# A change to a kernel

A Trainium2 kernel in raw Bass for eight cores. Each change is traced through the code before it is run; then its result is given, and at the end why.

## The inputs

From the reference program:

~~~python
kernel_name = 'mk_recurrent_d2_jaxref_1024_1cded3'
~~~

The reference program's inputs, by name, type and shape, before any split over the cores:

~~~text
L0_attn_x: float32 [8, 2048, 1024]
L0_attn_Wq: float32 [16, 64, 1024]
L0_attn_bq: float32 [16, 64]
L0_attn_Wk: float32 [16, 64, 1024]
L0_attn_bk: float32 [16, 64]
L0_attn_Wv: float32 [16, 64, 1024]
L0_attn_bv: float32 [16, 64]
L0_ffn_w_gate: float32 [2816, 1024]
L0_ffn_w_up: float32 [2816, 1024]
L0_ffn_w_down: float32 [1024, 2816]
L1_attn_norm_w: float32 [1024]
L1_attn_A_w: float32 [1024, 1024]
L1_attn_A_b: float32 [1024]
L1_attn_B_w: float32 [1024, 1024]
L1_attn_C_w: float32 [1024, 1024]
L1_attn_D_w: float32 [1024, 1024]
L1_attn_out_w: float32 [1024, 1024]
L1_attn_out_b: float32 [1024]
L1_ffn_norm_weight: float32 [1024]
L1_ffn_gate_w: float32 [8, 1024]
L1_ffn_w1: float32 [8, 2048, 1024]
L1_ffn_b1: float32 [8, 2048]
L1_ffn_w2: float32 [8, 1024, 2048]
L1_ffn_b2: float32 [8, 1024]
~~~

## The kernel

This version passes the check below. Parts that the changes do not touch are left out, as marked.

~~~python
import numpy as np
import ml_dtypes
import concourse.bass as bass
import concourse.mybir as mybir
from concourse.bass_types import AP
from concourse.bass_utils import run_bass_kernel_spmd
F32 = mybir.dt.float32
BF16 = mybir.dt.bfloat16
I32 = mybir.dt.int32
U16 = mybir.dt.uint16
AF = mybir.ActivationFunctionType
ALU = mybir.AluOpType
AX = mybir.AxisListType
B, S, D = 8, 2048, 1024
NT = S // 128
ND = D // 128
H, HD = 16, 64
NP = H // 2
FFN_I = 2816
MOE_H = 2048
NE = 8
class _NullInst:
    def then_inc(self, *a, **k):
        return self
class _NullEng:
    def __getattr__(self, name):
        def f(*a, **k):
            return _NullInst()
        return f
class Ctr:
    def __init__(self, handle):
        self.h = handle
        self.v = 0
    def bump(self, n=1):
        self.v += n
        return self.v
class Prog:
    def __init__(self, which, eng, sems):
        null = _NullEng()
        self.which = which
        self.te = eng if which == "tensor" else null
        self.ve = eng if which == "vector" else null
        self.se = eng if which == "scalar" else null
        self.gp = eng if which == "gpsimd" else null
        self.sy = eng if which == "sync" else null
        self.eng = eng
        for name, h in sems.items():
            setattr(self, name, Ctr(h))
        for g, n in SEM_GROUPS.items():
            setattr(self, g, [getattr(self, f"{g}{i}") for i in range(n)])
def run_block(nc, sems, narrative):
    with nc.Block() as block:
        @block.sync
        def _(e):
            narrative(Prog("sync", e, sems))
        @block.gpsimd
        def _(e):
            narrative(Prog("gpsimd", e, sems))
        @block.tensor
        def _(e):
            narrative(Prog("tensor", e, sems))
        @block.vector
        def _(e):
            narrative(Prog("vector", e, sems))
        @block.scalar
        def _(e):
            narrative(Prog("scalar", e, sems))
def alloc_sems(nc, names):
    return {n: nc.semaphore(n).__enter__() for n in names}
SEM_NAMES = ["sx0", "sx1", "sw0", "sw1", "sw2", "sw3", "gw0", "gw1", "gw2",
             "gw3", "gpd", "sac", "sb2", "ted", "ved", "sed", "std0", "std1",
             "stx0", "stx1", "pod", "scs", "zfs", "tal"]
SEM_GROUPS = {"rings": 8, "wfs": 3, "xts": 8, "xrs": 3, "b2s": 2, "oss": 2, "gas": 4,
              "fin": 4, "xld": 4, "xtr": 4, "rowl": 3, "qbo": 3, "wqk": 2,
              "wvl": 1, "cst": 2, "sot": 2, "wdt": 1, "sld": 1, "xml": 1, "x1o": 1,
              "nwl": 1, "zst": 1, "tst": 1, "zld": 4, "wfl": 4, "owl": 2, "x2l": 4}
SEM_NAMES += [f"{g}{i}" for g, n in SEM_GROUPS.items() for i in range(n)]
class _NSWrap:
    def __init__(self, nc, pfx):
        self._nc = nc
        self._pfx = pfx
    def alloc_sbuf_tensor(self, name, shape, dtype, **kw):
        return self._nc.alloc_sbuf_tensor(self._pfx + name, shape, dtype, **kw)
    def alloc_sbuf_tensor_at(self, name, shape, dtype, **kw):
        return self._nc.alloc_sbuf_tensor_at(self._pfx + name, shape, dtype, **kw)
    def __getattr__(self, a):
        return getattr(self._nc, a)
def phase_barrier(p):
    ctrs = [getattr(p, n) for n in SEM_NAMES]
    for eng in (p.te, p.ve, p.se, p.gp, p.sy):
        for c in ctrs:
            if c.v > 0:
                eng.wait_ge(c.h, c.v)
def strided_ap(t, offset, dims):
    base = t[:].ap[0]
    return AP(t[:].tensor, t[:].offset + offset, [list(base)] + [list(d) for d in dims])
def done_by(inst, ctr, n=1):
    inst.then_inc(ctr.h, n)
    return (ctr, ctr.bump(n))
def after(eng, *tokens):
    for t in tokens:
        if t is not None:
            eng.wait_ge(t[0].h, t[1])
def make_shared(nc, base):
    at = [(base + 31) // 32 * 32]
    sh = {}
    for name, rows, cols, dtype, size in (
            ("ident", 128, 128, BF16, 2), ("identf", 128, 128, F32, 4),
            ("maskd", 128, 128, BF16, 2), ("ones", 128, 128, BF16, 2),
            ("tri", 128, 128, BF16, 2), ("bqs", 128, 8, F32, 4), ("bks", 128, 8, F32, 4),
            ("rs", 128, 8, F32, 4), ("bst", 128, 48, F32, 4), ("mv", 128, 2 * NT, F32, 4),
            ("rstd", 128, NT, F32, 4), ("c0", 128, NT, F32, 4), ("kon", 128, 8, F32, 4),
            ("bm", 128, 64, F32, 4), ("rc", 128, 64, F32, 4),
            ("mv1", 128, 2 * NT, F32, 4), ("rstd1", 128, NT, F32, 4),
            ("c01", 128, NT, F32, 4), ("rq", 128, NT, F32, 4), ("nn", 128, 8, F32, 4),
            ("cf", 128, 8, F32, 4), ("b1s", 128, 128, F32, 4), ("abs", 128, 8, F32, 4),
            ("nwa", 128, 8, F32, 4), ("nw2a", 128, 8, F32, 4),
            ("gwf", 128, ND * NE, F32, 4), ("gws", 128, ND * NE, BF16, 2),
            ("rcs", 128, 2 * NE, F32, 4), ("zcol", 128, 1, F32, 4),
            ("wt1", 128, NT, F32, 4), ("wt2", 128, NT, F32, 4), ("ps1", 128, NT, I32, 4),
            ("ps2", 128, NT, I32, 4), ("cnt", 128, 1, F32, 4), ("flag", 128, 1, I32, 4)):
        sh[name] = nc.alloc_sbuf_tensor_at("s_" + name, [rows, cols], dtype, offset=at[0])
        at[0] += (cols * size + 31) // 32 * 32
    wa = at[0]
    sh["zT"] = nc.alloc_sbuf_tensor_at("s_zT", [128, ND * S], BF16, offset=wa)
    return sh, wa
def make_l0(nc, dram, pq, sh, wa, pfx="a_"):
    x_h = dram["x"]
    s_h = dram["s0"]
    x1_h = dram["x1"]
    gu_h = dram["wgu"]
    wd_h = dram["wd_flat"]
    wp_h = dram["wd_pre"]
    wp_ = wp_h.ap()
    wd2 = AP(wp_.tensor, wp_.offset, [[FFN_I, D], [1, FFN_I]])
    KB = 1024
    def place(name, shape, dtype, off):
        return nc.alloc_sbuf_tensor_at(pfx + name, shape, dtype, offset=off)
    ident, identf, maskd, ones = sh["ident"], sh["identf"], sh["maskd"], sh["ones"]
    bqs, bks, rs, bst = sh["bqs"], sh["bks"], sh["rs"], sh["bst"]
    mv, rstd, c0, kon = sh["mv"], sh["rstd"], sh["c0"], sh["kon"]
    bm, rc = sh["bm"], sh["rc"]
    mv1, rstd1, c01, rq, nn, cf = (sh["mv1"], sh["rstd1"], sh["c01"], sh["rq"], sh["nn"],
                                   sh["cf"])
    xa = wa + 88 * KB
    ta = xa + 44 * KB
    wgu = place("wgu", [128, 45056], BF16, wa)
    xt = [place(f"xt{i}", [128, D], F32, wa + (48 + 4 * i) * KB) for i in range(4)]
    xnb = [place(f"xnb{i}", [128, D], BF16, wa + (64 + 2 * i) * KB) for i in range(4)]
    xnT = place("xnT", [128, ND * S], BF16, xa)
    wqk = [place(f"wqk{i}", [128, 2 * D], BF16, xa + (32 + 4 * i) * KB) for i in range(2)]
    wv = place("wv", [128, 2 * D], BF16, xa + 40 * KB)
    wdT = place("wdT", [128, 22 * D], BF16, xa)
    qT = [place(f"qT{i}", [128, S], BF16, ta + 4 * i * KB) for i in range(2)]
    kT = [place(f"kT{i}", [128, S], BF16, ta + (8 + 4 * i) * KB) for i in range(2)]
    vb = ta + 16 * KB
    vs = [place(f"vs{i}", [128, NT * 260], BF16, vb + 8320 * i) for i in range(2)]
    ea = vb + 2 * 8320
    ex = [place(f"ex{i}", [128, D], BF16, ea + 2 * i * KB) for i in range(3)]
    sT = place("sT", [65, D], F32, ea + 6 * KB)
    so = [place(f"so{i}", [128, 512], F32, ea + (10 + 2 * i) * KB) for i in range(2)]
    ua = ea + 14 * KB
    row = [place(f"row{i}", [128, D], F32, ua + 4 * i * KB) for i in range(3)]
    qb = [place(f"qb{i}", [128, D], BF16, ua + (12 + 2 * i) * KB) for i in range(3)]
    xqT = [place(f"xqT{i}", [128, D], BF16, ua + (18 + 2 * i) * KB) for i in range(2)]
    bvr = place("bvr", [1, D], BF16, ua + 20 * KB)
    assert ua + 24 * KB <= 229344, ua + 24 * KB
    hh = place("hh", [128, FFN_I], F32, ta)
    hqT = [place(f"hqT{i}", [128, FFN_I], BF16, ta + 11264 + 5632 * i) for i in range(2)]
    ma = ta + 2 * 11264
    gg = place("gg", [128, D], F32, ma)
    st = place("st", [128, D], F32, ma + 4 * KB)
    xm = place("xm", [128, D], F32, ma + 8 * KB)
    xr = place("xr", [128, D], F32, ma + 12 * KB)
    nw2b = place("nw2b", [128, D], F32, ma + 16 * KB)
    zb = place("zb", [128, D], BF16, ma + 20 * KB)
    tb = place("tb", [128, D], BF16, ma + 22 * KB)
    assert ma + 24 * KB <= ua + 64, (ma + 24 * KB, ua)
    SL = [(s * 512, min(512, FFN_I - s * 512)) for s in range(6)]
    UNITS = [("d", u, 0, 0) for u in range(22)]
    for s_, (h0_, hw_) in enumerate(SL):
        for r_ in range(hw_ // 128):
            UNITS += [("w", s_, 0, r_), ("w", s_, 1, r_)]
    UNITS.insert(len(UNITS) - 5, ("x", 0, 0, 0))
    NU = len(UNITS)
    def blocks(ap):
        return ap.rearrange("p (n w) -> p n w", w=16)
    def spread(ap):
        return AP(ap.tensor, ap.offset, [list(ap.ap[0]), list(ap.ap[1]), [0, 16]])
    def pair(t, off, stride, n, w):
        b = t[:]
        return AP(b.tensor, b.offset + off, [list(b.ap[0]), [stride, n], [1, w]])
    def narrative(p, layer1):
        V, A, T, G, Y = p.ve, p.se, p.te, p.gp, p.sy
        given = {}
        nxt = layer1(p, given)
        k_xl, k_xn, k_xT, k_xfree = {}, {}, {}, {}
        def load_x(i):
            after(Y, k_xn.get(i - 4))
            k_xl[i] = done_by(Y.dma_start(out=xt[i % 4][:],
                                          in_=x_h.ap()[i * 128:(i + 1) * 128, :]),
                              p.xld[i % 4], 16)
        for i in range(4):
            load_x(i)
        for t, h in ((identf, "ident"), (bqs, "bq_act"), (bks, "bk_act")):
            k_con = done_by(Y.dma_start(out=t[:], in_=dram[h].ap()), p.cst0, 16)
        k_wqk, k_wv = {}, {}
        def load_wqk(hp, free=None):
            after(G, free)
            k_wqk[hp] = done_by(G.dma_start(
                out=wqk[hp % 2][:], in_=dram["wqk_t"].ap()[hp]), p.wqk[hp % 2], 16)
        def load_wv(g, free=None):
            after(G, free)
            k_wv[g] = done_by(G.dma_start(out=wv[:], in_=dram["wv_t"].ap()[g]),
                              p.wvl0, 16)
# ... lines 216 to 226 left out
        def stats(i):
# ... lines 228 to 242 left out
            k = done_by(G.tensor_tensor(c_, c_, kon[:, 4:5], ALU.mult), p.pod)
            after(A, k, k_xT.get(i - 4))
            k_xn[i] = done_by(A.activation(xnb[i % 4][:], xt[i % 4][:], AF.Identity,
                                           bias=c_, scale=r_), p.sed)
            if i + 4 < NT:
                load_x(i + 4)
            after(Y, k_xn[i])
            k_xT[i] = done_by(Y.dma_start_transpose(
                out=xnT[:].rearrange("p (j s) -> p j s", j=ND)[:, :, i * 128:(i + 1) * 128],
                in_=xnb[i % 4][:]), p.xtr[i % 4], 16)
# ... lines 253 to 300 left out
        def weights():
            for u, (kind, s, gu, r) in enumerate(UNITS):
# ... lines 303 to 320 left out
                elif kind == "d":
                    k_qfree[n] = done_by(Y.dma_start(
                        out=wp_h.ap()[s * 128:(s + 1) * 128, :], in_=q[:]),
                        p.qbo[n % 3], 16)
                    k_wd.append(k_qfree[n])
                else:
                    h0, hw = SL[s]
                    if s == 3:
                        after(Y, *(k_xT[i] for i in range(NT - 4, NT)))
                    b0 = s * 8192 + gu * ND * hw
                    k_qfree[n] = done_by(Y.dma_start_transpose(
                        out=wgu[:, b0:b0 + ND * hw].rearrange("p (j c) -> p j c", j=ND)
                        [:, :, r * 128:(r + 1) * 128], in_=q[:]), p.qbo[n % 3], 16)
                    k_ws[s].append(k_qfree[n])
        k_misc = {}
        nm = [0]
        busy = [False]
        def misc():
            n = nm[0]
            nm[0] += 1
            return 6 + n % 2
# ... lines 342 to 344 left out
        def proj_qk(hp, qt, which):
# ... lines 346 to 348 left out
            if hp == 0:
                after(T, *(k_xT[i] for i in range(4 * qt, 4 * qt + 4)))
            for j in range(ND):
                inst = T.matmul(pq[b][:],
# ... lines 353 to 363 left out
            (k_q, k_k)[which][hp, qt] = k
            busy[0] = False
            yield 1.0
        def proj_v(g, i):
# ... lines 368 to 370 left out
            if g == 0:
                after(T, k_xT[i])
            for j in range(ND):
                T.matmul(pq[b][:, 0:256], xnT[:, j * S + i * 128:j * S + (i + 1) * 128],
                         wv[:, j * 256:(j + 1) * 256], start=(j == 0), stop=False)
                yield 0.5
            k_vd[g] = done_by(T.matmul(pq[b][:, 0:256], ones[0:1, :],
                                       bvr[:, g * 256:(g + 1) * 256],
                                       start=False, stop=True), p.ted)
            after(A, k_vd[g], k_init)
            k = done_by(A.activation(
# ... lines 382 to 384 left out
            k_v[g, i] = k
            busy[0] = False
            yield 0.5
        def quarter0(n):
            yield from proj_qk(0, n, 0)
            yield from proj_qk(0, n, 1)
            for i in range(4 * n, 4 * n + 4):
                yield from proj_v(0, i)
# ... lines 393 to 412 left out
        STEPS = [(hp, qt, kc) for hp in range(NP) for qt in range(4)
                 for kc in range(4 * qt + 4)]
        NS = len(STEPS)
        def shape(n):
            hp, qt, kc = STEPS[n]
            c = max(0, kc - 4 * qt) * 128
            return c, 512 - c
        k_S, k_ex, k_av = {}, {}, {}
        k_sT, k_tr, k_so, k_st = {}, {}, {}, {}
        def scores(n):
# ... lines 423 to 433 left out
            if diag:
                for hd in range(2):
                    inst = T.matmul(pq[b + hd][:, c:c + 128], ident[:], maskd[:],
                                    start=False, stop=True)
            k_S[n] = done_by(inst, p.ted)
        def expo(n):
            c, w = shape(n)
            after(A, k_S[n])
            k_ex[n] = done_by(A.activation(
                pair(ex[n % 3], c, 512, 2, w), pair(pq[2 * (n % 2)], c, 512, 2, w),
                AF.Exp), p.sed)
# ... lines 445 to 457 left out
        def sums_out(u, n):
            after(A, k_av[n], k_tr.get(u - 1))
            A.activation(sT[:, 0:512], pq[4][0:65, :], AF.Identity)
            k_sT[u] = done_by(A.activation(sT[:, 512:1024], pq[5][0:65, :], AF.Identity),
                              p.sed)
# ... lines 463 to 489 left out
        FW = [96 + 64 + 33] + [97] * 5 + [64, 0]
        wt = [0.35 + shape(n)[1] / 512 for n in range(NS)]
        WST = sum(wt[0:40])
        tm = []
        for n in range(NS):
            w = shape(n)[1] / 512
            f = FW[STEPS[n][0]] * wt[n] / WST
            tm.append(max(0.25 + 0.67 * w + 0.224 * f, 0.3 + w))
        wsum = sum(tm)
        for i in range(4):
# ... lines 500 to 506 left out
        def work(cost):
            spent[1] += cost
            while wleft[0] and spent[0] < spent[1]:
                c = next(wgen, None)
                if c is None:
                    wleft[0] = False
                else:
                    spent[0] += c
# ... lines 515 to 529 left out
        def filler(cost, until=None):
            fcost[1] += cost
            while fleft[0] and (fcost[0] < fcost[1] or (until and not until())):
                c = next(fill, None)
                if c is None:
                    fleft[0] = False
                else:
                    fcost[0] += c
        pend = []
        def step(n, look):
# ... lines 540 to 553 left out
            if last:
                sums_out(u, n)
                pend.append((u, n + 2))
            if look < NS:
                expo(look)
# ... lines 559 to 561 left out
            if kc == 0 and qt == (0 if hp else 3) and hp + 2 < NP:
                load_wqk(hp + 2, k_pd[hp])
            if hp == NP - 1 and len(k_wdT) < ND and (n - 40 * hp) % 5 == 0:
                if not k_wdT:
                    after(Y, k_pd[NP - 1], k_vd[3], *k_wd)
                r = len(k_wdT)
                k_wdT.append(done_by(Y.dma_start_transpose(
                    out=wdT[:].rearrange("p (j n) -> p j n", j=22)
                    [:, :, r * 128:(r + 1) * 128],
# ... lines 571 to 593 left out
        def load_xr(t):
            if t >= NT:
                return
            r_ = row[(X1 + t) % 3]
            after(Y, k_rfree.get(X1 + t - 3))
            k_xr[t] = done_by(Y.dma_start(out=r_[:], in_=x_h.ap()[t * 128:(t + 1) * 128, :]),
                              p.rowl[(X1 + t) % 3], 16)
        def norm_x(t):
            if t >= NT:
                return
            r_ = row[(X1 + t) % 3]
            after(A, k_xr[t])
            k_xin[t] = done_by(A.activation(r_[:], r_[:], AF.Identity,
                                            bias=c0[:, t:t + 1], scale=rstd[:, t:t + 1]),
                               p.sed)
        k_gu, k_h, k_hT, k_dn, k_g, k_mx, k_x1, k_sl, k_xm = ({} for _ in range(9))
        def quant_x(t):
            n = nq[0]
            nq[0] += 1
            k_rfree[X1 + t], k = yield from quant(row[(X1 + t) % 3][:], qb[n % 3][:], 64,
                                                  k_xin[t], k_qfree.get(n - 3))
            after(Y, k, k_gu.get((t - 2, 5)))
            k_xq[t] = k_qfree[n] = done_by(Y.dma_start_transpose(
                out=xqT[t % 2][:].rearrange("p (j c) -> p j c", j=ND), in_=qb[n % 3][:]),
                p.qbo[n % 3], 16)
            load_xr(t + 3)
        PC = [(0, 1024), (1024, 1024), (2048, 768)]
        def quant_h(t, i):
            n = nq[0]
            nq[0] += 1
            o, w = PC[i]
            k_hq[t, i], k = yield from quant(hh[:, o:o + w], qb[n % 3][:, 0:w], w // 16,
                                             None, k_qfree.get(n - 3))
            after(Y, k, k_dn.get(t - 2))
            k_hT[t, i] = k_qfree[n] = done_by(Y.dma_start_transpose(
                out=hqT[t % 2][:, o:o + w].rearrange("p (j c) -> p j c", c=128),
                in_=qb[n % 3][:, 0:w]), p.qbo[n % 3], 16)
# ... lines 631 to 743 left out
        def token_rows(t):
            after(G, k_xr1[t], k_ts.get(t - 1))
            if t == 0:
                after(G, (p.nwl0, 16))
            k_xf[t] = done_by(G.tensor_tensor(tb[:], xr[:], nw2b[:], ALU.mult), p.pod)
            after(Y, k_xf[t])
            k_ts[t] = given["t", t] = done_by(Y.dma_start(
                out=dram["t"].ap()[t * 128:(t + 1) * 128, :], in_=tb[:]), p.tst0, 16)
        def run(gen):
            for _ in gen:
                pass
        def part(gen, cost):
            while cost > 0:
                c = next(gen, None)
                if c is None:
                    return
                cost -= c
# ... lines 761 to 846 left out
def make_l1_attn(nc, dram, pq, pfx="c_"):
# ... lines 848 to 857 left out
    xt = [nc.alloc_sbuf_tensor(f"xt{i}", [128, D], F32) for i in range(2)]
    xn1t = [nc.alloc_sbuf_tensor(f"xn1t{i}", [128, D], F32) for i in range(2)]
    xn2b = [nc.alloc_sbuf_tensor(f"xn2b{i}", [128, D], BF16) for i in range(2)]
    tmp = nc.alloc_sbuf_tensor("tmp", [128, D], F32)
    xn2T = nc.alloc_sbuf_tensor("xn2T", [128, ND * S], BF16)
    hT = nc.alloc_sbuf_tensor("hT", [128, ND * S], BF16)
    wsl = [nc.alloc_sbuf_tensor(f"wsl{i}", [128, 4 * ND * 128], BF16) for i in range(2)]
    owT = nc.alloc_sbuf_tensor("owT", [128, ND * D], BF16)
    ab_sb = nc.alloc_sbuf_tensor("ab_sb", [128, 8], F32)
    nwb = nc.alloc_sbuf_tensor("nwb", [128, D], F32)
    obb = nc.alloc_sbuf_tensor("obb", [128, D], F32)
    nwr = nc.alloc_sbuf_tensor("nwr", [1, D], BF16)
    obr = nc.alloc_sbuf_tensor("obr", [1, D], BF16)
    onesb = nc.alloc_sbuf_tensor("onesb", [1, 128], BF16)
    ident = nc.alloc_sbuf_tensor("ident_s", [128, 128], BF16)
    stats = nc.alloc_sbuf_tensor("stats", [128, 32], F32)
    ga = nc.alloc_sbuf_tensor("ga", [128, S], F32)
    gb_ = nc.alloc_sbuf_tensor("gb_", [128, S], F32)
    gc = nc.alloc_sbuf_tensor("gc", [128, S], F32)
    gd = nc.alloc_sbuf_tensor("gd", [128, S], F32)
    hs_ = nc.alloc_sbuf_tensor("hs_", [128, S], F32)
    zcol = nc.alloc_sbuf_tensor("zcol", [128, 1], F32)
    s1t = [nc.alloc_sbuf_tensor(f"s1t{i}", [128, D], F32) for i in range(2)]
    def narrative(p):
# ... lines 882 to 900 left out
        for (dst, row) in ((nwb, nwr), (obb, obr)):
            for vh in range(2):
                bank = pq[6 + vh]
                p.te.wait_ge(p.ved.h, ve_init)
                if len(se_bc) >= 2:
                    p.te.wait_ge(p.sed.h, se_bc[-2])
                p.te.matmul(bank[:], onesb[:], row[:, vh * 512:(vh + 1) * 512],
# ... lines 908 to 910 left out
                p.se.activation(dst[:, vh * 512:(vh + 1) * 512], bank[:],
                                AF.Identity, scale=1.0).then_inc(p.sed.h, 1)
                se_bc.append(p.sed.bump())
        se_bcast = se_bc[-1]
        sx = [p.sx0, p.sx1]
# ... lines 916 to 921 left out
        for i in range(NT):
# ... lines 923 to 933 left out
            _emit_layernorm(p, xn1t[sl][:], xt[sl][:], stt).then_inc(p.sed.h, 1)
            se_xn.append(p.sed.bump())
            p.sy.wait_ge(p.sed.h, se_xn[i])
            p.sy.dma_start(out=xn1_h.ap()[i * 128:(i + 1) * 128, :],
# ... lines 938 to 965 left out
            p.ve.nop()
            ve_x2.append(p.ved.v)
            bank = pq[4 + i % 2]
            pb_bf = bank[:].bitcast(BF16)
# ... lines 970 to 975 left out
            inst.then_inc(p.ted.h, 1)
            te_tr.append(p.ted.bump())
            p.ve.wait_ge(p.ted.h, te_tr[i])
            p.ve.tensor_copy(
                strided_ap(xn2T, i * 128, [[S, ND], [1, 128]]),
                pb_bf[:].rearrange("p (j c) -> p j c", j=ND)).then_inc(p.ved.h, 1)
            ve_evac.append(p.ved.bump())
            ve_x2[i] = ve_evac[i]
        ve_xn2T = ve_evac[-1]
# ... lines 985 to 989 left out
        for nk in range(ND):
# ... lines 991 to 1003 left out
            for w in range(4):
                for ch in range(4):
                    bank = pq[(w * 4 + ch) % 2]
                    if not (nk == 0 and w == 0 and ch < 2):
                        p.te.wait_ge(p.sed.h, se_ev[(w * 4 + ch - 2) % 100]
                                     if False else se_gprev2)
                    for j in range(ND):
                        inst = p.te.matmul(
# ... lines 1012 to 1098 left out
def make_l1_ffn(nc, dram, pq, pfx="d_"):
# ... lines 1100 to 1112 left out
    xt = [nc.alloc_sbuf_tensor(f"xt{i}", [128, D], F32) for i in range(2)]
    tmp = nc.alloc_sbuf_tensor("tmp", [128, D], F32)
    tb = [nc.alloc_sbuf_tensor(f"tb{i}", [128, D], BF16) for i in range(2)]
    tT = nc.alloc_sbuf_tensor("tT", [128, ND * S], BF16)
    acc = nc.alloc_sbuf_tensor("acc", [128, NT * D], F32)
    hTh = nc.alloc_sbuf_tensor("hTh", [128, NHC2 * 512], BF16)
    w1e = nc.alloc_sbuf_tensor("w1e", [128, ND * MOE_H], BF16)
    w2e = nc.alloc_sbuf_tensor("w2e", [128, NHC2 * D], BF16)
    gwTs = nc.alloc_sbuf_tensor("gwTs", [128, ND * NE], BF16)
    b1s = nc.alloc_sbuf_tensor("b1s", [128, 128], F32)
    b2r = nc.alloc_sbuf_tensor("b2r", [1, D], BF16)
    b2b = nc.alloc_sbuf_tensor("b2b", [128, D], F32)
    nwb = nc.alloc_sbuf_tensor("nwb", [128, D], F32)
    nwr = nc.alloc_sbuf_tensor("nwr", [1, D], BF16)
    onesb = nc.alloc_sbuf_tensor("onesb", [1, 128], BF16)
    ident = nc.alloc_sbuf_tensor("ident_s", [128, 128], BF16)
    stats = nc.alloc_sbuf_tensor("stats", [128, 32], F32)
    gl = nc.alloc_sbuf_tensor("gl", [128, NT * NE], F32)
    comb = nc.alloc_sbuf_tensor("comb", [128, NT * NE], F32)
    gsc = nc.alloc_sbuf_tensor("gsc", [128, 16], F32)
# ... lines 1133 to 1137 left out
    def narrative(p):
# ... lines 1139 to 1157 left out
        for vh in range(2):
# ... lines 1159 to 1164 left out
            p.se.activation(nwb[:, vh * 512:(vh + 1) * 512], bank[:],
                            AF.Identity, scale=1.0).then_inc(p.sed.h, 1)
            se_bc.append(p.sed.bump())
        se_bcast = se_bc[-1]
        sx = [p.sx0, p.sx1]
# ... lines 1170 to 1172 left out
        for i in range(NT):
# ... lines 1174 to 1206 left out
            p.se.activation(tb[sl][:], tmp[:], AF.Identity,
                            scale=stt[:, 2:3]).then_inc(p.sed.h, 1)
            se_t.append(p.sed.bump())
            bank = pq[4 + i % 2]
            pb_bf = bank[:].bitcast(BF16)
# ... lines 1212 to 1219 left out
            inst.then_inc(p.ted.h, 1)
            te_tr.append(p.ted.bump())
            p.ve.wait_ge(p.ted.h, te_tr[i])
            p.ve.tensor_copy(
                strided_ap(tT, i * 128, [[S, ND], [1, 128]]),
                pb_bf[:].rearrange("p (j c) -> p j c", j=ND)).then_inc(p.ved.h, 1)
            ve_evac.append(p.ved.bump())
        ve_tT = ve_evac[-1]
        se_lg = {}
# ... lines 1229 to 1283 left out
        for e in range(NE):
# ... lines 1285 to 1291 left out
            for q in range(4):
# ... lines 1293 to 1297 left out
                p.gp.dma_start(
# ... lines 1299 to 1301 left out
                    [:, :, q * 512:(q + 1) * 512]).then_inc(sq.h, 16)
                w1qv.append((sq, sq.bump(16)))
            if e >= 1:
                p.gp.wait_ge(p.ted.h, te_b_done)
# ... lines 1306 to 1435 left out
CAP = 576
NBLK = CAP // 128
SLOTS = NE * CAP
HALF = CAP // 2
K0 = 4
def make_l1(nc, dram, pq, sh, wa, pfx="e_"):
# ... lines 1442 to 1451 left out
    KB = 1024
    def place(name, shape, dtype, off):
        return nc.alloc_sbuf_tensor_at(pfx + name, shape, dtype, offset=off)
# ... lines 1455 to 1485 left out
    def temp(name, cols, dtype, nbytes):
        t = place(name, [128, cols], dtype, tmp[0])
        tmp[0] += nbytes
        return t
# ... lines 1490 to 1498 left out
    def b3(t, n, w):
        b = t[:]
        return AP(b.tensor, b.offset, [list(b.ap[0]), [1, n], [0, w]])
    def r3(t):
        return t[:].rearrange("p (t e) -> p t e", e=NE)
    def rc3(k):
        b = rcs[:]
        return AP(b.tensor, b.offset + k * NE, [list(b.ap[0]), [0, NT], [1, NE]])
    def two_banks(b):
        x = pq[b]
        return AP(x.tensor, x.offset, [list(x.ap[0]), [512, 2], [1, HALF]])
    def narrative(p, l0):
        V, A, T, G, Y = p.ve, p.se, p.te, p.gp, p.sy
# ... lines 1512 to 1533 left out
        def load_w(nk, free=None):
            for w in range(4):
                after(Y, k_wm.get((nk - 1, w)), free)
                k_wf[nk, w] = done_by(Y.dma_start(out=wf[w][:], in_=w_h.ap()[nk, w]),
                                      p.wfl[w], 16)
        def scale_w(nk, w):
            after(V, k_wf[nk, w])
            if w == 0:
                after(V, ab_free.get(nk - 2))
            k_w[nk] = k_wm[nk, w] = done_by(V.tensor_tensor(
                wb[nk % 2][:, w * D:(w + 1) * D].rearrange("p (j n) -> p j n", j=ND),
                wf[w][:].rearrange("p (j n) -> p j n", j=ND), b3(nwa, ND, 128),
                ALU.mult), p.ved)
        k_zT = {}
        def load_z(g):
            after(Y, l0["z", 4 * g + 3], l0["gu", 1])
            k_zT[g] = done_by(Y.dma_start_transpose(
                out=zT[:].rearrange("p (j s) -> p j s", j=ND)[:, :, g * 512:(g + 1) * 512],
                in_=z_h.ap()[g * 512:(g + 1) * 512, :]), p.zld[g], 16)
        load_w(0, l0["gu", 2])
        yield
# ... lines 1555 to 1566 left out
        def chunk(nk, ch):
            w_ = wb[nk % 2]
            r = n_ch[0] % 2
            n_ch[0] += 1
            for n, w in (("d", 3), ("b", 1), ("a", 0), ("c", 2)):
                b = "dbac".index(n)
                bank = pq[b]
                after(T, k_bank.get(b), k_w[nk])
                if nk == 0:
                    after(T, k_zT[ch], k_z12 if ch == 3 else None)
                for j in range(ND):
                    inst = T.matmul(bank[:], w_[:, w * D + j * 128:w * D + (j + 1) * 128],
                                    zT[:, j * S + ch * 512:j * S + (ch + 1) * 512],
                                    start=(j == 0), stop=(j == ND - 1))
                k_mm = done_by(inst, p.ted)
                g_ = gt[n][r]
                if n == "b":
                    after(V, k_mm, k_g["d"][r])
                    k_bank[b] = k_g["b"][r] = done_by(V.tensor_tensor(
                        g_[:], bank[:], gt["d"][r][:], ALU.mult), p.ved)
                    V.drain()
                    continue
                if n == "d":
                    after(A, k_mm, k_g["b"].get(r))
                    inst = A.activation(g_[:], bank[:], AF.Sigmoid)
                elif n == "a":
                    after(A, k_mm, k_hT.get(r))
                    inst = A.activation(g_[:], bank[:], AF.Sigmoid, bias=abs_[:, nk:nk + 1])
                else:
                    after(A, k_mm, k_hT.get(r))
                    inst = A.activation(g_[:], bank[:], AF.Sigmoid)
                k_bank[b] = k_g[n][r] = done_by(inst, p.sed)
                if n == "a":
                    after(V, k_g["a"][r])
                    init = zcol[:] if ch == 0 else carry[0]
                    V.tensor_tensor_scan(gt["b"][r][:], gt["a"][r][:], gt["b"][r][:],
                                         init, ALU.mult, ALU.add)
                    carry[0] = gt["b"][r][:, 511:512]
                    V.drain()
                elif n == "c":
                    after(V, k_g["c"][r])
                    k_hT[r] = done_by(V.tensor_tensor(
                        hT[:, nk * S + ch * 512:nk * S + (ch + 1) * 512],
                        gt["c"][r][:], gt["b"][r][:], ALU.mult), p.ved)
            ab_free[nk] = k_mm
        load_z(2)
        after(Y, l0["z", 12])
        k_z12 = done_by(Y.dma_start_transpose(
            out=zT[:].rearrange("p (j s) -> p j s", j=ND)[:, :, 1536:1664],
            in_=z_h.ap()[1536:1664, :]), p.zld3, 16)
        chunk(0, 0)
        load_w(1)
        yield
        chunk(0, 1)
        scale_w(1, 0)
        yield
        k_zT[3] = l0["z", NT - 1]
        after(Y, l0["t", NT - 1], l0["x1", NT - 1])
        k_tall = done_by(Y.dma_start(
            out=tall[:].rearrange("p (t d) -> p t d", d=D),
            in_=t_h.ap().rearrange("(t p) d -> p t d", p=128)), p.tal, 16)
        piece_tok, piece_free = {}, {}
        piece_next = [0]
        def load_piece():
            k = piece_next[0]
            if k >= 8 * NE:
                return
            piece_next[0] += 1
            e, i = k // 8, k % 8
            if k >= 8:
                after(G, piece_free[k - 8])
            if i < 4:
                d_ = ring[i][:].rearrange("p (j h) -> p j h", j=ND)
                s_ = w1_h.ap()[e].rearrange("(j p) h -> p j h", p=128) \
                    [:, :, i * 512:(i + 1) * 512]
            else:
                q = i - 4
                d_ = ring[i][:].rearrange("p (j d) -> p j d", j=4)
                s_ = w2_h.ap()[e].rearrange("(j p) d -> p j d", p=128) \
                    [:, 4 * q:4 * q + 4, :]
            piece_tok[k] = done_by(G.dma_start(out=d_, in_=s_), p.rings[k % 8], 16)
        after(G, l0["dn"], k_zT[3])
        for i in range(4):
            load_piece()
        chunk(0, 2)
        scale_w(1, 1)
        scale_w(1, 2)
        scale_w(1, 3)
        chunk(0, 3)
        lgp = pq[6]
        after(T, l0["g"], k_gw)
        for tc in range(NT):
            for j in range(ND):
                inst = T.matmul(lgp[:, tc * NE:(tc + 1) * NE],
                                zT[:, j * S + tc * 128:j * S + (tc + 1) * 128],
                                gws[:, j * NE:(j + 1) * NE],
                                start=(j == 0), stop=(j == ND - 1))
        k_lg = done_by(inst, p.ted)
        def top(src, one, best):
            V.tensor_reduce(best[:], r3(src), axis=AX.X, op=ALU.max)
            V.drain()
            V.tensor_tensor(r3(rk), r3(src), b3(best, NT, NE), ALU.is_equal)
            V.drain()
            V.tensor_tensor(r3(rk), r3(rk), rc3(0), ALU.mult)
            V.drain()
            V.tensor_reduce(mx[:], r3(rk), axis=AX.X, op=ALU.max)
            V.drain()
            V.tensor_tensor(r3(one), rc3(0), b3(mx, NT, NE), ALU.is_equal)
            V.drain()
        load_w(2)
        chunk(1, 0)
        after(V, k_lg, l0["rq"], l0["t", NT - 1])
        V.tensor_tensor(r3(lg), lgp[:, 0:W8].rearrange("p (t e) -> p t e", e=NE),
                        b3(rq, NT, NE), ALU.mult)
        V.drain()
        top(lg, oh1, m1)
        V.scalar_tensor_tensor(ta[:], oh1[:], -1e30, lg[:], ALU.mult, ALU.add)
        V.drain()
        top(ta, oh2, m2)
        k_m = done_by(V.tensor_tensor(msk[:], oh1[:], oh2[:], ALU.add), p.ved)
        k_d = done_by(V.tensor_tensor(m1[:], m1[:], m2[:], ALU.subtract), p.ved)
        after(A, k_d)
        A.activation(wt1[:], m1[:], AF.Sigmoid)
        k_wt = done_by(A.activation(wt2[:], m1[:], AF.Sigmoid, scale=-1.0), p.sed)
        chunk(1, 1)
        rkp = pq[7]
        after(T, k_m, k_tri)
        T.matmul(rkp[:, 0:W8], tri[:], msk[:], start=True, stop=False)
        for s in range(1, NT):
            inst = T.matmul(rkp[:, s * NE:W8], ones[:], msk[:, 0:W8 - s * NE],
                            start=False, stop=(s == NT - 1))
        done_by(inst, p.ted)
        ctp = pq[6]
        for tc in range(NT):
            inst = T.matmul(ctp[:, 0:NE], ones[:], msk[:, tc * NE:(tc + 1) * NE],
                            start=(tc == 0), stop=(tc == NT - 1))
        k_rk = done_by(inst, p.ted)
        after(V, k_rk, k_wt)
        V.tensor_scalar(ta[:], rkp[:, 0:W8], float(CAP), 1e6, ALU.is_ge, ALU.mult)
        V.tensor_tensor(r3(rk), rkp[:, 0:W8].rearrange("p (t e) -> p t e", e=NE),
                        rc3(1), ALU.add)
        V.tensor_reduce(cnt[:], ctp[:, 0:NE], axis=AX.X, op=ALU.max)
        V.drain()
        V.tensor_tensor(rk[:], rk[:], ta[:], ALU.add)
        V.tensor_scalar(flag[:], cnt[:], float(CAP), None, ALU.is_gt)
        V.drain()
        V.tensor_tensor(oh1[:], oh1[:], rk[:], ALU.mult)
        V.tensor_tensor(oh2[:], oh2[:], rk[:], ALU.mult)
        V.drain()
        V.tensor_reduce(m1[:], r3(oh1), axis=AX.X, op=ALU.add)
        V.tensor_reduce(m2[:], r3(oh2), axis=AX.X, op=ALU.add)
        V.drain()
        V.tensor_copy(ps1[:], m1[:])
        k_pos = done_by(V.tensor_copy(ps2[:], m2[:]), p.ved)
        last_slot = G.to_reg(SLOTS - 1)
        after(G, k_pos, k_fill, k_tall)
        for tc in range(NT):
            for ps in (ps1, ps2):
                k_sc = done_by(G.indirect_dma_start(
                    out=xs_h.ap(), out_offset=bass.IndirectOffsetOnAxis(ps[:, tc:tc + 1], 0),
                    in_=tall[:, tc * D:(tc + 1) * D], in_offset=None,
                    bounds_check=last_slot, oob_is_err=False), p.scs, 16)
        scale_w(2, 0)
        scale_w(2, 1)
        chunk(1, 2)
        scale_w(2, 2)
        scale_w(2, 3)
        chunk(1, 3)
        k_xT, k_mm1 = {}, {}
        def load_xT(e):
            if e < NE:
                after(Y, k_mm1.get(e - 2), k_sc if e == 0 else None,
                      k_first if e == 1 else None)
                k_xT[e] = done_by(Y.dma_start_transpose(
                    out=xTe[e % 2][:].rearrange("p (j c) -> p j c", j=ND),
                    in_=xs_h.ap()[e * CAP:(e + 1) * CAP, :]), p.xrs[e % 2], 16)
        for nk in range(2, K0):
            load_w(nk + 1)
            if nk == K0 - 1:
                load_xT(0)
            for ch in range(4):
                chunk(nk, ch)
                for w in ((), (0, 1), (2, 3), ())[ch]:
                    scale_w(nk + 1, w)
        k_first = k_hT[(n_ch[0] - 1) % 2]
        k_wfree = k_wm[K0, 3]
        k_b2, b2_free = {}, {}
        def load_b2(e):
            after(Y, b2_free.get(e - 2), k_first if e < 2 else None)
            k_b2[e] = done_by(Y.dma_start(
                out=b2b[e % 2][:],
                in_=b2_h.ap()[:, e * D:(e + 1) * D].partition_broadcast(128)),
                p.b2s[e % 2], 16)
        load_b2(0)
        after(G, k_sc, k_xT[0])
        for i in range(4):
            load_piece()
        k_h, k_mm2, k_o = {}, {}, {}
        ost_n = [0]
        for e in range(NE):
            if e + 1 < NE:
                load_b2(e + 1)
            load_xT(e + 1)
            after(T, k_xT[e])
            for hc in range(16):
                b = (hc % 2) * 2
                if hc % 4 == 0:
                    after(T, piece_tok[e * 8 + hc // 4])
                after(T, k_bank.get(b), k_bank.get(b + 1))
                wp = ring[hc // 4]
                for j in range(ND):
                    for n in range(2):
                        inst = T.matmul(
                            pq[b + n][:, 0:HALF],
                            wp[:, j * 512 + (hc % 4) * 128: j * 512 + (hc % 4 + 1) * 128],
                            xTe[e % 2][:, j * CAP + n * HALF: j * CAP + (n + 1) * HALF],
                            start=(j == 0), stop=(j == ND - 1))
                k_mm = done_by(inst, p.ted)
                if hc % 4 == 3:
                    piece_free[e * 8 + hc // 4] = k_mm
                    load_piece()
                after(A, k_mm, k_pos if e == 0 and hc == 0 else None)
                k_bank[b] = k_bank[b + 1] = k_h[e] = done_by(A.activation(
                    hTe[:, hc * CAP:(hc + 1) * CAP].rearrange("p (n c) -> p n c", n=2),
                    two_banks(b), AF.Gelu, bias=b1s[:, e * 16 + hc: e * 16 + hc + 1]),
                    p.sed)
            k_mm1[e] = k_mm
            after(T, k_h[e], k_pos if e == 0 else None)
            for q in range(4):
                after(T, piece_tok[e * 8 + 4 + q])
            for blk in range(NBLK + 1):
                o_ = ost[ost_n[0] % 2]
                k_o_free = k_o.get(ost_n[0] - 2)
                s0 = e * CAP + blk * 128
                if blk == NBLK:
                    b = 4 + (blk % 2) * 2
                    after(T, k_mm2.get(b))
                    for hc in range(16):
                        for half in range(2):
                            inst = T.matmul(
                                pq[b][64 * half:64 * half + 64, :],
                                hTe[:, hc * CAP + blk * 128: (hc + 1) * CAP],
                                ring[4 + hc // 4][:, (hc % 4) * D + half * 512:
                                                  (hc % 4) * D + (half + 1) * 512],
                                start=(hc == 0), stop=(hc == 15),
                                tile_position=(0, 64 * half))
                    k_mm = done_by(inst, p.ted)
                    after(V, k_mm, k_b2[e], k_o_free)
                    for half in range(2):
                        q_ = slice(64 * half, 64 * half + 64)
                        k_mm2[b] = done_by(V.tensor_tensor(
                            o_[q_, 0:512], pq[b][q_, :],
                            b2b[e % 2][q_, half * 512:(half + 1) * 512], ALU.add), p.ved)
                    after(Y, k_mm2[b])
                    for half in range(2):
                        k_o[ost_n[0]] = done_by(Y.dma_start(
                            out=os_h.ap()[s0:s0 + 64, half * 512:(half + 1) * 512],
                            in_=o_[64 * half:64 * half + 64, 0:512]), p.oss[ost_n[0] % 2], 16)
                    ost_n[0] += 1
                    continue
                for half in range(2):
                    b = 4 + (blk % 2) * 2 + half
                    after(T, k_mm2.get(b))
                    for hc in range(16):
                        inst = T.matmul(
                            pq[b][:],
                            hTe[:, hc * CAP + blk * 128: hc * CAP + (blk + 1) * 128],
                            ring[4 + hc // 4][:, (hc % 4) * D + half * 512:
                                              (hc % 4) * D + (half + 1) * 512],
                            start=(hc == 0), stop=(hc == 15))
                    k_mm = done_by(inst, p.ted)
                    after(V, k_mm, k_b2[e])
                    if half == 0:
                        after(V, k_o_free)
                    k_mm2[b] = done_by(V.tensor_tensor(
                        o_[:, half * 512:(half + 1) * 512], pq[b][:],
                        b2b[e % 2][:, half * 512:(half + 1) * 512], ALU.add), p.ved)
                after(Y, k_mm2[b])
                k_o[ost_n[0]] = done_by(Y.dma_start(
                    out=os_h.ap()[s0:s0 + 128, :], in_=o_[:]), p.oss[ost_n[0] % 2], 16)
                ost_n[0] += 1
            b2_free[e] = k_mm2[b]
            for q in range(4):
                piece_free[e * 8 + 4 + q] = k_mm
            for q in range(4):
                load_piece()
        k_moe = k_mm
        k_oall = [k_o[ost_n[0] - 2], k_o[ost_n[0] - 1]]
        k_gy, gb_free, k_xg = {}, {}, {}
        def gather_pair(tc):
            r = tc % 2
            after(Y, k_moe if tc == 0 else k_gy.get(tc - 8))
            k_xg[tc] = done_by(Y.dma_start(
                out=gy[:, tc * D:(tc + 1) * D], in_=x_h.ap()[tc * 128:(tc + 1) * 128, :]),
                p.xts[tc % 8], 16)
            after(G, *(k_oall if tc == 0 else ()))
            after(G, gb_free.get(tc - 2))
            ks = []
            for n, (ps, buf) in enumerate(((ps1, gb0), (ps2, gb1))):
                ks.append(done_by(G.indirect_dma_start(
                    out=buf[r][:], out_offset=None, in_=os_h.ap(),
                    in_offset=bass.IndirectOffsetOnAxis(ps[:, tc:tc + 1], 0),
                    bounds_check=last_slot, oob_is_err=False), p.gas[2 * r + n], 16))
            return ks
        def gate_tile(tc, ks):
            r = tc % 2
            g_ = gy[:, tc * D:(tc + 1) * D]
            after(A, k_xg[tc])
            k = done_by(A.activation(g_, g_, AF.Identity, bias=c0[:, tc:tc + 1],
                                     scale=rstd[:, tc:tc + 1]), p.sed)
            after(V, k, *ks)
            V.scalar_tensor_tensor(g_, gb0[r][:], wt1[:, tc:tc + 1], g_,
                                   ALU.mult, ALU.add)
            V.drain()
            k_gy[tc] = gb_free[tc] = done_by(V.scalar_tensor_tensor(
                g_, gb1[r][:], wt2[:, tc:tc + 1], g_, ALU.mult, ALU.add), p.ved)
        k_pair = {}
        after(Y, *k_oall)
        load_w(K0 + 1)
        for tc in range(2):
            k_pair[tc] = gather_pair(tc)
        seen = [0]
        def gate_step():
            seen[0] += 1
            tc = seen[0] - 3
            if 0 <= tc < NT:
                gate_tile(tc, k_pair[tc])
                if tc + 2 < NT:
                    k_pair[tc + 2] = gather_pair(tc + 2)
        k_ow = {}
        def load_ow(i, free):
            after(G, *free)
            k_ow[i] = done_by(G.dma_start(
                out=ow[i][:].rearrange("p (j n) -> p j n", j=4),
                in_=dram["outwT"].ap()[i * 512:(i + 1) * 512, :]
                .rearrange("(j p) n -> p j n", p=128)), p.owl[i], 16)
        for nk in range(K0, ND):
            if K0 < nk < ND - 1:
# ... lines 1905 to 1918 left out
        def load_x(tc):
            if tc < NT:
                after(Y, k_ab if tc % 4 >= 2 else None, k_moe, b2_free[NE - 1],
                      k_x2f.get(tc - 4))
                k_x2[tc] = done_by(Y.dma_start(
                    out=xt2[tc % 4][:], in_=x_h.ap()[tc * 128:(tc + 1) * 128, :]),
                    p.x2l[tc % 4], 16)
        after(T, k_ow[0], k_ow[1], k_hT[0], k_hT[1], k_ob)
        for tc in range(3):
            load_x(tc)
        left = list(range(seen[0] - 2, NT))
        for tc in range(NT):
# ... lines 1931 to 1944 left out
            for half in range(2):
                b = 4 + (tc % 2) * 2 + half
                after(T, k_ps.get(b), k_mm2.get(b))
                T.matmul(pq[b][:], ones[0:1, :], obr[:, half * 512:(half + 1) * 512],
                         start=True, stop=False)
                for j in range(ND):
                    inst = T.matmul(pq[b][:], hT[:, j * S + tc * 128: j * S + (tc + 1) * 128],
                                    ow[j // 4][:, (j % 4) * D + half * 512:
                                               (j % 4) * D + (half + 1) * 512],
                                    start=False, stop=(j == ND - 1))
                k_y = done_by(inst, p.ted)
                after(V, k_y, k_n)
# ... lines 1957 to 1969 left out
_EXT_INPUTS = [
# ... lines 1971 to 1981 left out
_INTERNALS = [("s0", [S, D]), ("x1", [S, D]), ("xn1", [S, D]), ("s1", [S, D]),
              ("os", [SLOTS, D])]
_INTERNALS_BF = [("wd_pre", [FFN_I, D]), ("xs", [SLOTS, D]), ("z", [S, D]), ("t", [S, D])]
def build_fused():
    nc = bass.Bass("TRN2", target_bir_lowering=False)
    dram = {}
    for n, sh in _EXT_INPUTS:
        dram[n] = nc.dram_tensor(n, sh, F32, kind="ExternalInput")
    for n, sh in _INTERNALS:
        dram[n] = nc.dram_tensor(n, sh, F32, kind="Internal")
    for n, sh in _INTERNALS_BF:
        dram[n] = nc.dram_tensor(n, sh, BF16, kind="Internal")
    dram["out"] = nc.dram_tensor("out", [S, D], F32, kind="ExternalOutput")
    psum = nc.alloc_psum_tensor("psum", [128, 4096], F32)
# ... lines 1996 to 2005 left out
    def narrative(p):
        narrA(p, narrE)
        with p.eng.If(p.eng.value_load(sh["flag"][0:1, 0:1])):
            phase_barrier(p)
            narrC(p)
            phase_barrier(p)
            narrD(p)
# ... lines 2013 to 2085 left out
def kernel(**inputs):
    shared, x = _prep_inputs(inputs)
    nc = build_fused()
    maps = [dict(shared, x=np.ascontiguousarray(x[b])) for b in range(B)]
    res = run_bass_kernel_spmd(nc, maps, core_ids=list(range(B)))
    return np.stack([r["out"] for r in res.results])
~~~

## The check

Each version is built for the chip and then run in the instruction-level simulator with its race detector on. The run must end, and the outputs must be finite and agree with the reference within bounds. A version can fail by a data race, a semaphore race, a deadlock, NaN or inf, wrong values, a read of memory that it has not written, or a refusal by the build. The simulator fills memory that was never written with NaN and refuses most reads of bytes that still belong to an earlier tile.

## Change 1, to the kernel above

~~~diff
--- before.py
+++ after.py
@@ -73,7 +73,7 @@
 SEM_GROUPS = {"rings": 8, "wfs": 3, "xts": 8, "xrs": 3, "b2s": 2, "oss": 2, "gas": 4,
               "fin": 4, "xld": 4, "xtr": 4, "rowl": 3, "qbo": 3, "wqk": 2,
               "wvl": 1, "cst": 2, "sot": 2, "wdt": 1, "sld": 1, "xml": 1, "x1o": 1,
-              "nwl": 1, "zst": 1, "tst": 1, "zld": 4, "wfl": 4, "owl": 2, "x2l": 4}
+              "nwl": 1, "zst": 1, "tst": 1, "zld": 4, "wfl": 4, "owl": 2, "x2l": 4, "scw": 4}
 SEM_NAMES += [f"{g}{i}" for g, n in SEM_GROUPS.items() for i in range(n)]
 class _NSWrap:
     def __init__(self, nc, pfx):
@@ -1720,12 +1720,16 @@
         k_pos = done_by(V.tensor_copy(ps2[:], m2[:]), p.ved)
         last_slot = G.to_reg(SLOTS - 1)
         after(G, k_pos, k_fill, k_tall)
+        k_scw = []
         for tc in range(NT):
             for ps in (ps1, ps2):
+                after(G, k_scw[-4] if len(k_scw) >= 4 else None)
                 k_sc = done_by(G.indirect_dma_start(
                     out=xs_h.ap(), out_offset=bass.IndirectOffsetOnAxis(ps[:, tc:tc + 1], 0),
                     in_=tall[:, tc * D:(tc + 1) * D], in_offset=None,
-                    bounds_check=last_slot, oob_is_err=False), p.scs, 16)
+                    bounds_check=last_slot, oob_is_err=False), p.scw[len(k_scw) % 4], 16)
+                k_scw.append(k_sc)
+        k_sc = k_scw[-4:]
         scale_w(2, 0)
         scale_w(2, 1)
         chunk(1, 2)
@@ -1735,7 +1739,7 @@
         k_xT, k_mm1 = {}, {}
         def load_xT(e):
             if e < NE:
-                after(Y, k_mm1.get(e - 2), k_sc if e == 0 else None,
+                after(Y, k_mm1.get(e - 2), *(k_sc if e == 0 else ()),
                       k_first if e == 1 else None)
                 k_xT[e] = done_by(Y.dma_start_transpose(
                     out=xTe[e % 2][:].rearrange("p (j c) -> p j c", j=ND),
@@ -1758,7 +1762,7 @@
                 in_=b2_h.ap()[:, e * D:(e + 1) * D].partition_broadcast(128)),
                 p.b2s[e % 2], 16)
         load_b2(0)
-        after(G, k_sc, k_xT[0])
+        after(G, *k_sc, k_xT[0])
         for i in range(4):
             load_piece()
         k_h, k_mm2, k_o = {}, {}, {}
~~~

### Trace

1. The diff, in order.
   - `SEM_GROUPS` gains `"scw": 4`, so `SEM_NAMES` gains `scw0` to `scw3`.
   - The scatter loop of `make_l1` gets a list `k_scw`, a wait on G for the token four places back, and the counter `p.scw[len(k_scw) % 4]` in place of `p.scs`. After the loop `k_sc` becomes the last four tokens. DRAM `xs`, SBUF `tall`, `ps1` and `ps2` are touched as before.
   - `load_xT` unpacks `k_sc` when `e == 0`.
   - The G wait before ring pieces 4 to 7 unpacks `k_sc`.

2. Do the new names exist before use? The comprehension on `SEM_NAMES` runs after the dictionary is written, so it yields `scw0` to `scw3`. `Prog.__init__` makes a `Ctr` for each semaphore it is handed, then sets `self.scw` to the four of them. No existing attribute is called `scw`; `scs` is a different name. The call that allocates the semaphores lies in the left-out part of `build_fused`.

3. Does the semaphore count fit? The base list has 24 names. The groups sum to 30 (`rings` to `gas`), 20 (`fin` to `wqk`), 9 (`wvl` to `x1o`) and 17 (`nwl` to `x2l`), which is 76. The total was 100 and is now 104. The Trainium skill's overview gives 256 hardware semaphores per NeuronCore, of which some are reserved, so four more likely still fit.

4. The loop by hand, 32 trips (`NT` = 16, two index columns each).
   - Trips 0 to 3: the length is below 4, `after(G, None)` emits nothing, and the counters `scw0` to `scw3` are promised 16 each.
   - Trip 4: length 4, `k_scw[-4]` is entry 0, token (`scw0`, 16). G waits for it, then issues on `scw[0]` with promise 32.
   - Trip 17: `k_scw[-4]` is entry 13, on `scw1` with value 64 (entries 1, 5, 9, 13). The new DMA is on 17 % 4 = 1, value 80.
   - Trip 31: waits for entry 27 on `scw3`, value 112, and promises 128.
   The semaphore waited on is always the one about to be reused.

5. Can different increments meet one of these waits? The DMA page warns that two DMAs in flight on one semaphore can fill an intermediate count together. Here scatter n is issued only after scatter n-4 has reached its full count, so each `scw` semaphore has at most one DMA in flight. Each multiple of 16 has exactly one meaning.

6. Do the last four tokens stand for all 32 scatters? They are entries 28 to 31, at value 128 on `scw0` to `scw3`. Eight scatters of 16 on each make 128, so the four waits together cover 32 completions, as the single value 512 on `scs` did.

7. `load_xT(0)` reads `xs_h` rows 0 to 575 on the Y queue. It is called at `nk == K0 - 1`, which is 3, after `k_sc` has been rebound to the list; the closure reads the later binding. `*(k_sc if e == 0 else ())` passes four tuples, legal for `after`. For `e >= 1` the tuple is empty, but Y has already passed the four waits in `load_xT(0)`, so later transposes of `xs` remain behind all scatters.

8. `after(G, *k_sc, k_xT[0])` unpacks four tuples and a fifth. Pieces 4 to 7 are written to their ring buffers only afterwards. Any overlay of `tall` with those places is in left-out lines, but the ordering is as strong as before. `load_b2(0)` comes on Y after `load_xT(0)`, so it too is behind the four waits.

9. Could another reader of `k_sc` or `p.scs` break? A list passed unexpanded to `after` would fail at `t[0].h`. Every printed use is unpacked. Lines 1905 to 1918, 1931 to 1944 and 1957 to 1969 are left out and are not guessed at.

10. Can the new G waits close a cycle? They wait only for DMAs that G issued earlier, whose inputs `k_pos`, `k_fill` and `k_tall` were met before the loop. Ring pieces 0 to 3 were queued before it. Nothing a scatter needs comes from a later G instruction, so this is a delay and no cycle.

11. Scatter against scatter in `xs`: up to four remain unordered where up to 32 were. Valid slots are distinct by the rank in `rk`; overflow ranks get 1e6 added and exceed `last_slot`, so bounds checking drops them. In the fallback branch `phase_barrier` waits for `scw` at 128, the reached total, and skips `scs` if its count is 0.

12. No printed line yields a fault. The riskiest access is the read of `xs` by `load_xT(0)`, closed by the four waits at 128. The remaining doubt is an unseen use of `k_sc` or `scs`. The forecast is that the version passes.

Verdict before the run: it passes the check (chance of passing: 94 in 100).

### Result

The version passed the check.

## Why change 1 passed

A near version failed with a semaphore race:

~~~text
SemaphoreRace: Pool (I-2379) waits for semaphore $121 scs >= 16, which can be met by Pool (I-2375) (incremented it to 16) and also by Pool (I-2378) (incremented it to 64): on hardware the wait may pass after either.
~~~

From that version to this one:

~~~diff
--- before.py
+++ after.py
@@ -74,5 +74,5 @@
               "fin": 4, "xld": 4, "xtr": 4, "rowl": 3, "qbo": 3, "wqk": 2,
               "wvl": 1, "cst": 2, "sot": 2, "wdt": 1, "sld": 1, "xml": 1, "x1o": 1,
-              "nwl": 1, "zst": 1, "tst": 1, "zld": 4, "wfl": 4, "owl": 2, "x2l": 4}
+              "nwl": 1, "zst": 1, "tst": 1, "zld": 4, "wfl": 4, "owl": 2, "x2l": 4, "scw": 4}
 SEM_NAMES += [f"{g}{i}" for g, n in SEM_GROUPS.items() for i in range(n)]
 class _NSWrap:
@@ -1728,6 +1728,7 @@
                     out=xs_h.ap(), out_offset=bass.IndirectOffsetOnAxis(ps[:, tc:tc + 1], 0),
                     in_=tall[:, tc * D:(tc + 1) * D], in_offset=None,
-                    bounds_check=last_slot, oob_is_err=False), p.scs, 16)
+                    bounds_check=last_slot, oob_is_err=False), p.scw[len(k_scw) % 4], 16)
                 k_scw.append(k_sc)
+        k_sc = k_scw[-4:]
         scale_w(2, 0)
         scale_w(2, 1)
@@ -1739,5 +1740,5 @@
         def load_xT(e):
             if e < NE:
-                after(Y, k_mm1.get(e - 2), k_sc if e == 0 else None,
+                after(Y, k_mm1.get(e - 2), *(k_sc if e == 0 else ()),
                       k_first if e == 1 else None)
                 k_xT[e] = done_by(Y.dma_start_transpose(
@@ -1762,5 +1763,5 @@
                 p.b2s[e % 2], 16)
         load_b2(0)
-        after(G, k_sc, k_xT[0])
+        after(G, *k_sc, k_xT[0])
         for i in range(4):
             load_piece()
~~~

The riskiest line is the new wait inside the scatter loop, `after(G, k_scw[-4] if len(k_scw) >= 4 else None)`. It asks for an intermediate count while other scatters are in flight. The DMA page of the Trainium skill says why that is unsafe on a shared semaphore: in-flight DMAs fill the count together, and completion is not in issue order.

`p.scw[len(k_scw) % 4]` keeps it right. Scatter n goes on the semaphore of scatter n-4, and is issued only after that one's full count. Each `scw` semaphore therefore has at most one DMA in flight, and every multiple of 16 has one meaning.

The near version kept `p.scs` for all 32. By the fifth scatter, four were pending, promising 16, 32, 48 and 64. The message says exactly this: I-2379 waits for `scs >= 16`, which I-2375 (to 16) or I-2378 (to 64) can meet. The added `"scw": 4` and the changed counter are the cure.

One semaphore no longer counts all 32 scatters, so `k_sc = k_scw[-4:]` carries the end: 128 on each of four, 8 × 16. The kernel before the change also shared `scs`, but its printed waits used only the last token, 512, which needs all 32 increments.

The deciding rule comes from the message, and the skill page agrees.

The trace in hindsight. The forecast was right. Step 5 decided it: each `scw` semaphore holds one pending scatter, so no two increments can meet one wait. Step 6 closed the end of the loop: 32 scatters, 8 per semaphore, 128 each, against 512 before. Recounted: 24 + 76 = 100 names, then 104; entry 13 at 64, entry 17 at 80, entry 27 at 112, entry 31 at 128.

Step 9 left open an unseen use of `k_sc`, and steps 2 and 12 touched left-out lines; the pass shows that none of them broke the checked run. Whether the checked run entered the fallback branch of step 11 is not shown. How the unordered scatters of step 11 behave on a chip is not run.

To carry over. When a change limits how many DMAs are in flight by waiting for an earlier one, check that the awaited semaphore has no DMA pending that the wait does not count, unless its increment is ordered after the increments that the wait counts. When the completions are spread over several semaphores, check also that the later consumers wait for the last token of each.
